# A change to a kernel

A Trainium2 kernel in raw Bass. Each change is traced through the code before it is run; then its result is given, and at the end why.

## The inputs

From the reference program:

~~~python
kernel_name = 'mk_early_fusion_d1_tok_img1024_r4_230333'
~~~

The reference program's inputs, by name, type and shape:

~~~text
x: float32 [64, 3, 96, 96]
txt: float32 [64, 32, 256]
L0_tok_W_lin: float32 [256, 768]
L0_tok_b_lin: float32 [256]
L0_tok_class_token: float32 [1, 1, 256]
L0_tok_position_embeddings: float32 [1, 37, 256]
L0_attn_W_dq: float32 [256, 64]
L0_attn_W_uq: float32 [64, 256]
L0_attn_q_ln_g: float32 [64]
L0_attn_q_ln_b: float32 [64]
L0_attn_W_dkv: float32 [256, 64]
L0_attn_W_ukv: float32 [64, 512]
L0_attn_kv_ln_g: float32 [64]
L0_attn_kv_ln_b: float32 [64]
L0_attn_W_o: float32 [256, 256]
L0_ffn_w12: float32 [8, 1024, 256]
L0_ffn_w3: float32 [8, 256, 512]
L0_ffn_gate_w: float32 [8, 256]
~~~

## The kernel

This version passes the check below. Parts that the changes do not touch are left out, as marked.

~~~python
import concourse.bass as bass
from concourse import mybir
from contextlib import ExitStack
P = 128
BATCH, IMG, TXT = 64, 36, 32
S = 1 + IMG + TXT
TOKENS = BATCH * S
TOKEN_TILES = -(-TOKENS // P)
PADDED = TOKEN_TILES * P
D = 256
F = 768
FK = F // P
DK = D // P
IMG_TOKENS = BATCH * IMG
PER_TILE = P // IMG
EMB = PER_TILE * IMG
IMG_TILES = -(-BATCH // PER_TILE)
HEADS, DH = 16, 16
GROUPS = 4
UNITS = HEADS // GROUPS
PAIR = 2 * S
PROJ = D // 4
E = 8
TOP = 2
HID = 512
HK = HID // P
TILES = (TOKENS * TOP - E) // P + E
SLOTS = TILES * P
REC = D + 4
REC_ID, REC_SLOT, REC_P1, REC_P2 = D, D + 1, D + 2, D + 3
OUT_ROWS = TOKENS + P
EPS = 1e-5
MASKED = -1e30
def build(nc, patches, txt, w_lin, b_lin, cls, pos, w_down, gamma, beta, w_uq, w_ukv, w_o, w12, w3, gate, out):
    fp32 = mybir.dt.float32
    i32 = mybir.dt.int32
    ALU = mybir.AluOpType
    ACT = mybir.ActivationFunctionType
    AX = mybir.AxisListType
    h_rows = nc.dram_tensor("h_rows", [PADDED, D], fp32, kind="Internal").ap()
    slot_rows = nc.dram_tensor("slot_rows", [SLOTS, REC], fp32, kind="Internal").ap()
    ctx = ExitStack()
    with ctx:
        sems = {}
        def sem(name):
            sems[name] = ctx.enter_context(nc.semaphore(name))
            return sems[name]
        def sb(stack, name, shape, dt=fp32):
            return stack.enter_context(nc.sbuf_tensor(name, shape, dt))
        def ps(stack, name, shape, dt=fp32):
            return stack.enter_context(nc.psum_tensor(name, shape, dt))
        rows = sb(ctx, "rows", [P, TOKEN_TILES, REC])
        scores_all = sb(ctx, "scores_all", [P, TOKEN_TILES, E])
        ident = sb(ctx, "ident", [P, P])
        consts_ready = sem("consts_ready")
        pads_cleared = sem("pads_cleared")
        until_gate(nc, sb, ps, sem, locals())
        route_and_experts(nc, ctx, sb, ps, sem, locals())
def until_gate(nc, sb, ps, sem, env):
    with ExitStack() as ctx:
        w_down_sb = sb(ctx, "w_down_sb", [P, DK, P])
        gamma_sb = sb(ctx, "gamma_sb", [P, 1])
        beta_sb = sb(ctx, "beta_sb", [P, 1])
        w_qk = sb(ctx, "w_qk", [P, UNITS, P])
        w_v = sb(ctx, "w_v", [P, D])
        w_o_sb = sb(ctx, "w_o_sb", [P, DK, D])
        gate_sb = sb(ctx, "gate_sb", [P, DK, E])
        minus_half = sb(ctx, "minus_half", [P, 2])
        c_t = sb(ctx, "c_t", [P, PADDED])
        o_t = sb(ctx, "o_t", [P, DK, PADDED])
        k_diag = sb(ctx, "k_diag", [P, UNITS, GROUPS, PAIR])
        v_sb = [sb(ctx, f"v_sb{n}", [S, HEADS, DH + 1]) for n in range(2)]
        env = {**env, **locals()}
        embed(nc, sb, ps, sem, env)
        compress(nc, sb, ps, sem, env)
        attention(nc, sb, ps, sem, env)
        output(nc, sb, ps, sem, env)
def after(eng, semaphore, value):
    if not (isinstance(value, int) and value <= 0):
        eng.wait_ge(semaphore, value)
def run_steps(eng, body, head, end, total):
    def peeled(n, count):
        body(n, n % 2, lambda k: 0 <= n - k < count)
    for n in range(head):
        peeled(n, total)
    with eng.Fori(0, (end - head) // 2) as i:
        for j in range(2):
            body(i * 2 + (head + j), (head + j) % 2, lambda k: True)
    return peeled
def parity_count(unit, s, par):
    return 16 * unit * (s // 2 + 1) if isinstance(s, int) else (s - par + 2) * (8 * unit)
def row_of(rows, t):
    if isinstance(t, int):
        return rows[:, t, 0:D]
    return rows[:, bass.ds(t, 1), 0:D].rearrange("p a d -> p (a d)")
def embed(nc, sb, ps, sem, env):
    ALU = env["ALU"]
    patches, txt, h_rows, slot_rows, ident = (env[n] for n in ("patches", "txt", "h_rows", "slot_rows", "ident"))
    w_down_sb, gamma_sb, beta_sb, w_qk, w_v, w_o_sb, gate_sb, minus_half, o_t, k_diag, v_sb = (
        env[n] for n in ("w_down_sb", "gamma_sb", "beta_sb", "w_qk", "w_v", "w_o_sb", "gate_sb", "minus_half",
                         "o_t", "k_diag", "v_sb"))
    out, consts_ready, pads_cleared = env["out"], env["consts_ready"], env["pads_cleared"]
    by_batch = h_rows[0:TOKENS, :].rearrange("(b s) d -> b s d", s=S)
    with ExitStack() as ctx:
        w_lin_sb = sb(ctx, "w_lin_sb", [P, FK, D])
        patch_sb = [sb(ctx, f"patch_sb{n}", [P, FK, EMB]) for n in range(2)]
        emb_sb = [sb(ctx, f"emb_sb{n}", [EMB, D]) for n in range(2)]
        base_sb = sb(ctx, "base_sb", [EMB, D])
        img_pos_sb = sb(ctx, "img_pos_sb", [EMB, D])
        cls_sb = sb(ctx, "cls_sb", [BATCH, D])
        cls_pos_sb = sb(ctx, "cls_pos_sb", [BATCH, D])
        zero_rows = sb(ctx, "zero_rows", [P, REC])
        ps_emb = [ps(ctx, f"ps_emb{n}", [P, 512])[0:EMB, 0:D] for n in range(2)]
        patch_in = [sem(f"patch_in{n}") for n in range(2)]
        w_lin_in, small_in, base_in = sem("w_lin_in"), sem("small_in"), sem("base_in")
        emb_mm, emb_added = sem("emb_mm"), sem("emb_added")
        emb_stored = [sem(f"emb_stored{n}") for n in range(2)]
        base_ready, rows_laid, zeros_made = sem("base_ready"), sem("rows_laid"), sem("zeros_made")
        SMALL = 8
        block = ctx.enter_context(nc.Block())
        def batches(t):
            return min(PER_TILE, BATCH - t * PER_TILE)
        @block.sync
        def _(sp):
            sp.dma_start(w_lin_sb[:, :, :], env["w_lin"].rearrange("(k p) d -> p k d", p=P)).then_inc(w_lin_in, 16)
            for t in range(IMG_TILES):
                n = batches(t) * IMG
                if t >= 2:
                    sp.wait_ge(emb_mm, t - 1)
                sp.dma_start(patch_sb[t % 2][:, :, 0:n],
                             patches[:, t * EMB:t * EMB + n].rearrange("(k p) n -> p k n", p=P)
                             ).then_inc(patch_in[t % 2], 16)
                if t == 1:
                    sp.dma_start(w_down_sb[:, :, :],
                                 env["w_down"].rearrange("(k p) d -> p k d", p=P)).then_inc(small_in, 16)
                    sp.dma_start(gamma_sb[:, :], env["gamma"]).then_inc(small_in, 16)
                    sp.dma_start(beta_sb[:, :], env["beta"]).then_inc(small_in, 16)
                    sp.wait_ge(zeros_made, 1)
                    spread = w_qk[:, :, :].rearrange("p u (g d) -> p (u g) d", g=GROUPS)
                    sp.dma_start(spread[0:PROJ, :, 0:DH],
                                 env["w_uq"].rearrange("p (h d) -> p h d", d=DH)).then_inc(small_in, 16)
                    sp.dma_start(spread[PROJ:P, :, 0:DH],
                                 env["w_ukv"][:, 0:D].rearrange("p (h d) -> p h d", d=DH)).then_inc(small_in, 16)
                    sp.dma_start(w_v[PROJ:P, :], env["w_ukv"][:, D:2 * D]).then_inc(small_in, 16)
                    sp.dma_start(w_o_sb[:, :, :],
                                 env["w_o"].rearrange("(k p) d -> p k d", p=P)).then_inc(small_in, 16)
                    sp.dma_start(gate_sb[:, :, :],
                                 env["gate"].rearrange("(k p) e -> p k e", p=P)).then_inc(small_in, 16)
            sp.wait_ge(small_in, 16 * SMALL)
        @block.gpsimd
        def _(pool):
            pool.memset(w_qk[:, :, :], 0.0).then_inc(zeros_made, 1)
            pool.memset(zero_rows[:, :], 0.0).then_inc(zeros_made, 1)
            pool.memset(minus_half[:, :], -0.5).then_inc(consts_ready, 1)
            for n in range(2):
                pool.memset(v_sb[n][:, :, :], 1.0).then_inc(consts_ready, 1)
            pool.memset(k_diag[:, :, :, :], 0.0).then_inc(consts_ready, 1)
            pool.memset(o_t[:, :, TOKENS:PADDED], 0.0).then_inc(consts_ready, 1)
            pool.memset(ident[:, :], 0.0).then_inc(consts_ready, 1)
            pool.wait_ge(consts_ready, 6)
            pool.affine_select(out=ident[:, :], in_=ident[:, :], compare_op=ALU.not_equal, fill=1.0, base=0,
                               pattern=[[-1, P]], channel_multiplier=1).then_inc(consts_ready, 1)
            pool.wait_ge(zeros_made, 2)
            for t in range(0, TILES, 4):
                pool.dma_start(slot_rows[t * P:(t + 4) * P, :].rearrange("(n p) c -> p n c", p=P),
                               zero_rows[:, :].unsqueeze(1).to_broadcast([P, 4, REC])).then_inc(pads_cleared, 16)
            pool.dma_start(out[PADDED:OUT_ROWS, :], zero_rows[0:OUT_ROWS - PADDED, 0:D]).then_inc(pads_cleared, 16)
            pool.dma_start(h_rows[TOKENS:PADDED, :], zero_rows[0:PADDED - TOKENS, 0:D]).then_inc(pads_cleared, 16)
            pool.wait_ge(pads_cleared, 16 * (TILES // 4 + 2))
        @block.scalar
        def _(act):
            act.dma_start(base_sb[:, :], env["b_lin"].to_broadcast([EMB, D])).then_inc(base_in, 16)
            for n in range(PER_TILE):
                act.dma_start(img_pos_sb[n * IMG:(n + 1) * IMG, :], env["pos"][1:1 + IMG, :]).then_inc(base_in, 16)
            act.dma_start(cls_sb[:, :], env["cls"].to_broadcast([BATCH, D])).then_inc(base_in, 16)
            act.dma_start(cls_pos_sb[:, :], env["pos"][0:1, :].to_broadcast([BATCH, D])).then_inc(base_in, 16)
            act.dma_start(by_batch[:, 1 + IMG:S, :], txt.rearrange("(b t) d -> b t d", t=TXT)).then_inc(rows_laid, 16)
            act.wait_ge(base_ready, 2)
            act.dma_start(by_batch[:, 0, :], cls_sb[:, :]).then_inc(rows_laid, 16)
            for t in range(IMG_TILES):
                act.wait_ge(emb_added, t + 1)
                for n in range(batches(t)):
                    act.dma_start(by_batch[t * PER_TILE + n, 1:1 + IMG, :],
                                  emb_sb[t % 2][n * IMG:(n + 1) * IMG, :]).then_inc(emb_stored[t % 2], 16)
            act.wait_ge(rows_laid, 32)
            for n in range(2):
                act.wait_ge(emb_stored[n], 16 * sum(batches(t) for t in range(n, IMG_TILES, 2)))
        @block.vector
        def _(dve):
            dve.wait_ge(base_in, 16 * (PER_TILE + 3))
            dve.tensor_tensor(base_sb[:, :], base_sb[:, :], img_pos_sb[:, :], ALU.add).then_inc(base_ready, 1)
            dve.tensor_tensor(cls_sb[:, :], cls_sb[:, :], cls_pos_sb[:, :], ALU.add).then_inc(base_ready, 1)
            dve.wait_ge(base_ready, 2)
            for t in range(IMG_TILES):
                n = batches(t) * IMG
                dve.wait_ge(emb_mm, t + 1)
                if t >= 2:
                    dve.wait_ge(emb_stored[t % 2], 16 * PER_TILE * (t // 2))
                dve.tensor_tensor(emb_sb[t % 2][0:n, :], ps_emb[t % 2][0:n, :], base_sb[0:n, :],
                                  ALU.add).then_inc(emb_added, 1)
        @block.tensor
        def _(pe):
            pe.wait_ge(w_lin_in, 16)
            for t in range(IMG_TILES):
                n = batches(t) * IMG
                pe.wait_ge(patch_in[t % 2], 16 * (t // 2 + 1))
                if t >= 2:
                    pe.wait_ge(emb_added, t - 1)
                for k in range(FK):
                    mm = pe.matmul(ps_emb[t % 2][0:n, :], patch_sb[t % 2][:, k, 0:n], w_lin_sb[:, k, :],
                                   start=(k == 0), stop=(k == FK - 1))
                mm.then_inc(emb_mm, 1)
def compress(nc, sb, ps, sem, env):
    ALU, ACT = env["ALU"], env["ACT"]
    h_rows, rows, ident, minus_half, w_down_sb, gamma_sb, beta_sb, c_t = (
        env[n] for n in ("h_rows", "rows", "ident", "minus_half", "w_down_sb", "gamma_sb", "beta_sb", "c_t"))
    with ExitStack() as ctx:
        stats1 = sb(ctx, "stats1", [P, 6])
        mv1 = sb(ctx, "mv1", [P, 2])
        rstd1 = sb(ctx, "rstd1", [P, 1])
        h_in = [sb(ctx, f"h_in{n}", [P, D]) for n in range(2)]
        xn = [sb(ctx, f"xn{n}", [P, D]) for n in range(2)]
        xn_t = [sb(ctx, f"xn_t{n}", [P, DK, P]) for n in range(2)]
        stats_c = sb(ctx, "stats_c", [P, 2, 6])
        mv_c = sb(ctx, "mv_c", [P, 2, 2])
        rstd_c = sb(ctx, "rstd_c", [P, 2])
        cn = [sb(ctx, f"cn{n}", [P, P]) for n in range(2)]
        ps_xt = [ps(ctx, f"ps_xt{n}", [P, 512])[:, 0:D].rearrange("p (k s) -> p k s", k=DK) for n in range(2)]
        ps_down = [ps(ctx, f"ps_down{n}", [P, 512])[:, 0:P] for n in range(2)]
        ps_ct = [ps(ctx, f"ps_ct{n}", [P, 512])[:, 0:P] for n in range(2)]
# ... lines 231 to 238 left out
        N = TOKEN_TILES
        HEAD, ALL = 5, N + 3
        END = HEAD + (N - HEAD) // 2 * 2
        block = ctx.enter_context(nc.Block())
        def run(eng, body):
            peeled = run_steps(eng, body, HEAD, END, N)
            for s in range(END, ALL):
                peeled(s, N)
        @block.sync
        def _(sp):
            def body(s, par, active):
                if active(0):
                    after(sp, xn_ready, s - 1)
                    after(sp, h_kept, s - 1)
                    src = h_rows[s * P:(s + 1) * P, :] if isinstance(s, int) else h_rows[bass.ds(s * P, P), :]
                    sp.dma_start(h_in[par][:, :], src).then_inc(loaded[par], 16)
            run(sp, body)
        @block.gpsimd
        def _(pool):
            def body(s, par, active):
                if active(0):
                    pool.wait_ge(mv1_done, s + 1)
                    after(pool, xn_ready, s)
                    pool.tensor_tensor(rstd1[:, :], mv1[:, 1:2], minus_half[:, 0:1], ALU.pow).then_inc(rstd1_done, 1)
                if active(2):
                    pool.wait_ge(mv_c_done, s - 1)
                    after(pool, cn_ready, s - 2)
                    pool.tensor_tensor(rstd_c[:, :], mv_c[:, :, 1], minus_half[:, :], ALU.pow).then_inc(rstd_c_done, 1)
                if active(0):
                    pool.wait_ge(rstd1_done, s + 1)
                    pool.tensor_copy(row_of(rows, s), h_in[par][:, :]).then_inc(h_kept, 1)
            run(pool, body)
        @block.scalar
        def _(act):
            def body(s, par, active):
                if active(3):
                    act.wait_ge(ct_done, s - 2)
                    b = s - 3
                    dst = c_t[:, b * P:(b + 1) * P] if isinstance(b, int) else c_t[:, bass.ds(b * P, P)]
                    act.activation(dst, ps_ct[1 - par], ACT.Identity, bias=beta_sb[:, 0:1],
                                   scale=gamma_sb[:, 0:1]).then_inc(ct_copied, 1)
                if active(1):
                    act.wait_ge(xt_done, s)
                    after(act, down_done, s - 2)
                    act.activation(xn_t[1 - par][:, :, :], ps_xt[1 - par], ACT.Copy).then_inc(xt_copied, 1)
            run(act, body)
        @block.tensor
        def _(pe):
            def body(s, par, active):
                if active(2):
                    pe.wait_ge(xt_copied, s - 1)
                    after(pe, cn_ready, s - 3)
                    for k in range(DK):
                        mm = pe.matmul(ps_down[par], xn_t[par][:, k, :], w_down_sb[:, k, :], start=(k == 0),
                                       stop=(k == DK - 1))
                    mm.then_inc(down_done, 1)
                if active(3):
                    pe.wait_ge(cn_ready, s - 2)
                    after(pe, ct_copied, s - 4)
                    pe.transpose(ps_ct[1 - par], cn[1 - par][:, :], ident[:, :]).then_inc(ct_done, 1)
                if active(1):
                    pe.wait_ge(xn_ready, s)
                    after(pe, xt_copied, s - 2)
                    for k in range(DK):
                        mm = pe.transpose(ps_xt[1 - par][:, k, :], xn[1 - par][:, k * P:(k + 1) * P], ident[:, :])
                    mm.then_inc(xt_done, 1)
            run(pe, body)
        @block.vector
        def _(dve):
            def body(s, par, active):
                if active(1):
                    dve.wait_ge(rstd1_done, s)
                    after(dve, xt_done, s - 2)
                    dve.tensor_scalar(xn[1 - par][:, :], h_in[1 - par][:, :], mv1[:, 0:1], rstd1[:, 0:1], ALU.subtract,
                                      ALU.mult).then_inc(xn_ready, 1)
                if active(3):
                    dve.wait_ge(rstd_c_done, s - 2)
                    after(dve, ct_done, s - 4)
                    for n in range(2):
                        last = dve.tensor_scalar(cn[1 - par][:, n * PROJ:(n + 1) * PROJ],
                                                 ps_down[1 - par][:, n * PROJ:(n + 1) * PROJ], mv_c[:, n, 0:1],
                                                 rstd_c[:, n:n + 1], ALU.subtract, ALU.mult)
                    last.then_inc(cn_ready, 1)
                if active(0):
                    dve.wait_ge(loaded[par], parity_count(1, s, par))
                    dve.bn_stats(stats1[:, :], h_in[par][:, :]).then_inc(stats1_done, 1)
                if active(2):
                    dve.wait_ge(down_done, s - 1)
                    dve.bn_stats(stats_c[:, 0, :], ps_down[par][:, 0:PROJ])
                if active(0):
                    dve.wait_ge(stats1_done, s + 1)
                if active(2):
                    dve.bn_stats(stats_c[:, 1, :], ps_down[par][:, PROJ:P]).then_inc(stats_c_done, 1)
                if active(0):
                    dve.bn_aggr(mv1[:, :], stats1[:, :]).then_inc(aggr1, 1)
                    dve.wait_ge(aggr1, s + 1)
                if active(2):
                    dve.wait_ge(stats_c_done, s - 1)
                if active(0):
                    dve.tensor_scalar(mv1[:, 1:2], mv1[:, 1:2], EPS, None, ALU.add).then_inc(mv1_done, 1)
                if active(2):
                    for n in range(2):
                        stat = dve.bn_aggr(mv_c[:, n, :], stats_c[:, n, :])
                    stat.then_inc(aggr_c, 1)
                    dve.wait_ge(aggr_c, s - 1)
                    dve.tensor_scalar(mv_c[:, :, 1], mv_c[:, :, 1], EPS, None, ALU.add).then_inc(mv_c_done, 1)
            run(dve, body)
def attention(nc, sb, ps, sem, env):
    ALU, ACT, AX = env["ALU"], env["ACT"], env["AX"]
    w_qk, w_v, c_t, o_t, k_diag, v_sb, ident = (
        env[n] for n in ("w_qk", "w_v", "c_t", "o_t", "k_diag", "v_sb", "ident"))
    with ExitStack() as ctx:
        c_pair = sb(ctx, "c_pair", [P, PAIR])
        q_t = sb(ctx, "q_t", [P, UNITS, PAIR])
        scores = [sb(ctx, f"scores{n}", [S, HEADS, S]) for n in range(2)]
        probs = [sb(ctx, f"probs{n}", [S, HEADS, S]) for n in range(2)]
        zeros_out = sb(ctx, "zeros_out", [S, HEADS, S])
        row_max = sb(ctx, "row_max", [S, HEADS])
        p_t = [sb(ctx, f"p_t{n}", [S, GROUPS * S]) for n in range(2)]
        inv_sum = sb(ctx, "inv_sum", [S, HEADS])
        o_norm = sb(ctx, "o_norm", [S, HEADS, DH])
        ps_scores = ps(ctx, "ps_scores", [P, UNITS, 512])
        ps_pt = [ps(ctx, f"ps_pt{n}", [P, 512]) for n in range(2)]
        ps_out = ps(ctx, "ps_out", [P, 512])
        ps_mixed = ps(ctx, "ps_mixed", [P, 512])
        ps_o = ps_out[0:S, 0:HEADS * (DH + 1)].rearrange("p (h d) -> p h d", h=HEADS)
        ps_v = ps_mixed[0:S, 0:D]
        ps_ot = ps_mixed[:, D:D + DK * S].rearrange("p (k s) -> p k s", k=DK)
        pair_ready = sem("pair_ready")
        qk_done, qk_copied = sem("qk_done"), sem("qk_copied")
        v_done, v_copied = sem("v_done"), sem("v_copied")
        scores_done, scores_copied, causal_done = sem("scores_done"), sem("scores_copied"), sem("causal_done")
        zero_marked, zero_masked, max_done, shifted, exp_done = (
            sem("zero_marked"), sem("zero_masked"), sem("max_done"), sem("shifted"), sem("exp_done"))
        pt_done, pt_copied, pv_unit = sem("pt_done"), sem("pt_copied"), sem("pv_unit")
        inv_done, o_ready, ot_done, ot_copied = sem("inv_done"), sem("o_ready"), sem("ot_done"), sem("ot_copied")
        HEAD, END, ALL = 6, BATCH, BATCH + 4
        block = ctx.enter_context(nc.Block())
        def run(eng, body):
            peeled = run_steps(eng, body, HEAD, END, BATCH)
            for s in range(END, ALL):
                peeled(s, BATCH)
        @block.gpsimd
        def _(pool):
            masked = pool.to_reg(MASKED)
            def body(s, par, active):
                if active(0) and par == 0:
                    after(pool, v_done, s)
                    src = c_t[:, s * S:s * S + PAIR] if isinstance(s, int) else c_t[:, bass.ds(s * S, PAIR)]
                    pool.tensor_copy(c_pair[:, :], src).then_inc(pair_ready, 2)
                if active(1):
                    copied = s if isinstance(s, int) else pool.to_reg(s)
                    pool.wait_ge(env["consts_ready"], 7)
                    pool.wait_ge(scores_copied, copied)
                    sc = scores[1 - par]
                    pool.affine_select(out=sc[:, :, :], in_=sc[:, :, :], compare_op=ALU.is_ge, fill=masked, base=0,
                                       pattern=[[0, HEADS], [-1, S]], channel_multiplier=1).then_inc(causal_done, 1)
            run(pool, body)
        @block.scalar
        def _(act):
            def body(s, par, active):
                if active(1):
                    act.wait_ge(scores_done, s)
                    after(act, shifted, s - 2)
                    act.activation(scores[1 - par][:, :, :].rearrange("p (u g) s -> p u (g s)", u=UNITS),
                                   ps_scores[0:S, :, 0:GROUPS * S], ACT.Copy).then_inc(scores_copied, 1)
                if active(4):
                    b = s - 4
                    act.wait_ge(ot_done, s - 3)
                    dst = o_t[:, :, b * S:(b + 1) * S] if isinstance(b, int) else o_t[:, :, bass.ds(b * S, S)]
                    act.activation(dst, ps_ot, ACT.Copy).then_inc(ot_copied, 1)
                def copy_turned(u):
                    n = (s - 3) * UNITS + u
                    act.wait_ge(pt_done, n + 1)
                    after(act, pv_unit, n - 1)
                    act.activation(p_t[u % 2][:, :], ps_pt[u % 2][0:S, 0:GROUPS * S], ACT.Copy).then_inc(pt_copied, 1)
                if active(3):
                    for u in range(UNITS):
                        copy_turned(u)
                if active(0) and par == 0:
                    act.wait_ge(qk_done, s + 2)
                    act.activation(q_t[:, :, :].rearrange("p (a u) s -> p a (u s)", a=2), ps_scores[:, 0:2, 0:2 * PAIR],
                                   ACT.Copy)
                    for g in range(GROUPS):
                        part = slice(32 * g, 32 * g + 32)
                        copy = act.activation(k_diag[part, :, g, :].rearrange("p (a u) s -> p a u s", a=2),
                                              ps_scores[part, 2:4, 0:2 * PAIR].rearrange("p a (u s) -> p a u s", u=2),
                                              ACT.Copy)
                    copy.then_inc(qk_copied, 2)
                if active(1):
                    act.wait_ge(v_done, s)
                    after(act, pv_unit, (s - 2) * UNITS)
                    act.activation(v_sb[1 - par][:, :, 0:DH], ps_v.rearrange("p (h d) -> p h d", h=HEADS),
                                   ACT.Copy).then_inc(v_copied, 1)
                if active(2):
                    act.wait_ge(shifted, s - 1)
                    act.activation(probs[par][:, :, :], probs[par][:, :, :], ACT.Exp,
                                   scale=float(DH) ** -0.5).then_inc(exp_done, 1)
            run(act, body)
        @block.tensor
        def _(pe):
            def body(s, par, active):
                if active(1):
                    pe.wait_ge(qk_copied, s + par)
                    after(pe, scores_copied, s - 1)
                    at = (1 - par) * S
                    for u in range(UNITS):
                        mm = pe.matmul(ps_scores[0:S, u, 0:GROUPS * S], q_t[:, u, at:at + S],
                                       k_diag[:, u, :, at:at + S], start=True, stop=True)
                    mm.then_inc(scores_done, 1)
                if active(4):
                    pe.wait_ge(o_ready, s - 3)
                    after(pe, v_copied, min(s - 1, BATCH) if isinstance(s, int) else s - 1)
                    for k in range(DK):
                        mm = pe.transpose(ps_ot[:, k, :],
                                          o_norm[:, k * (P // DH):(k + 1) * (P // DH), :].rearrange("p h d -> p (h d)"),
                                          ident[0:S, 0:S])
                    mm.then_inc(ot_done, 1)
                def turn(u):
                    n = (s - 3) * UNITS + u
                    if u == 0:
                        pe.wait_ge(exp_done, s - 2)
                    after(pe, pt_copied, n - 1)
                    for g in range(GROUPS):
                        mm = pe.transpose(ps_pt[u % 2][0:S, g * S:(g + 1) * S], probs[1 - par][:, u * GROUPS + g, :],
                                          ident[0:S, 0:S])
                    mm.then_inc(pt_done, 1)
                def times_v(u):
                    n = (s - 3) * UNITS + u
                    if u == 0:
                        pe.wait_ge(v_copied, s - 2)
                        after(pe, o_ready, s - 3)
                    pe.wait_ge(pt_copied, n + 1)
                    for g in range(GROUPS):
                        mm = pe.matmul(ps_o[:, u * GROUPS + g, :], p_t[u % 2][:, g * S:(g + 1) * S],
                                       v_sb[1 - par][:, u * GROUPS + g, :], start=True, stop=True)
                    mm.then_inc(pv_unit, 1)
                if active(3):
                    turn(0)
                    turn(1)
                if active(1):
                    after(pe, v_copied, s - 1)
                    after(pe, ot_copied, s - 3)
                    at = (1 - par) * S
                    pe.matmul(ps_v, c_pair[PROJ:P, at:at + S], w_v[PROJ:P, :], start=True, stop=True).then_inc(v_done, 1)
                if active(3):
                    times_v(0)
                    turn(2)
                    times_v(1)
                    turn(3)
                if active(0) and par == 0:
                    pe.wait_ge(pair_ready, s + 2)
                    after(pe, scores_copied, s)
                    for n, part in ((0, slice(0, PROJ)), (1, slice(PROJ, P))):
                        for u in range(UNITS):
                            mm = pe.matmul(ps_scores[:, 2 * n + u // 2, (u % 2) * PAIR:(u % 2 + 1) * PAIR],
                                           w_qk[part, u, :], c_pair[part, :], start=True, stop=True)
                    mm.then_inc(qk_done, 2)
                if active(3):
                    times_v(2)
                    times_v(3)
            run(pe, body)
        @block.vector
        def _(dve):
            def body(s, par, active):
                if active(4):
                    dve.wait_ge(pv_unit, (s - 3) * UNITS)
                    dve.reciprocal(inv_sum[:, :], ps_o[:, :, DH]).then_inc(inv_done, 1)
                if active(2):
                    dve.wait_ge(causal_done, s - 1)
                    dve.tensor_scalar(zeros_out[:, :, :], scores[par][:, :, :], 0.0, MASKED, ALU.is_equal,
                                      ALU.mult).then_inc(zero_marked, 1)
                if active(4):
                    dve.wait_ge(inv_done, s - 3)
                    after(dve, ot_done, s - 4)
                    dve.tensor_tensor(o_norm[:, :, :], ps_o[:, :, 0:DH],
                                      inv_sum[:, :].unsqueeze(2).to_broadcast([S, HEADS, DH]),
                                      ALU.mult).then_inc(o_ready, 1)
                if active(2):
                    dve.wait_ge(zero_marked, s - 1)
                    dve.tensor_tensor(scores[par][:, :, :], scores[par][:, :, :], zeros_out[:, :, :],
                                      ALU.add).then_inc(zero_masked, 1)
                    dve.wait_ge(zero_masked, s - 1)
                    dve.tensor_reduce(row_max[:, :], scores[par][:, :, :], AX.X, ALU.max).then_inc(max_done, 1)
                    dve.wait_ge(max_done, s - 1)
                    after(dve, pt_done, (s - 3) * UNITS)
                    dve.tensor_tensor(probs[par][:, :, :], scores[par][:, :, :],
                                      row_max[:, :].unsqueeze(2).to_broadcast([S, HEADS, S]),
                                      ALU.subtract).then_inc(shifted, 1)
            run(dve, body)
def output(nc, sb, ps, sem, env):
    ALU, ACT = env["ALU"], env["ACT"]
    out, rows, scores_all, ident, minus_half, w_o_sb, gate_sb, o_t = (
        env[n] for n in ("out", "rows", "scores_all", "ident", "minus_half", "w_o_sb", "gate_sb", "o_t"))
    with ExitStack() as ctx:
        o_tile = [sb(ctx, f"o_tile{n}", [P, DK, P]) for n in range(2)]
        h_out = [sb(ctx, f"h_out{n}", [P, D]) for n in range(2)]
        stats2 = sb(ctx, "stats2", [P, 6])
        mv2 = sb(ctx, "mv2", [P, 2])
        rstd2 = sb(ctx, "rstd2", [P, 1])
        xn2 = [sb(ctx, f"xn2{n}", [P, D]) for n in range(2)]
        xn2_t = [sb(ctx, f"xn2_t{n}", [P, DK, P]) for n in range(2)]
        ps_wo = [ps(ctx, f"ps_wo{n}", [P, 512])[:, 0:D] for n in range(2)]
        ps_x2t = [ps(ctx, f"ps_x2t{n}", [P, 512])[:, 0:D].rearrange("p (k s) -> p k s", k=DK) for n in range(2)]
        ps_gate = [ps(ctx, f"ps_gate{n}", [P, 512])[:, 0:E] for n in range(2)]
        o_ready, wo_done, h_out_ready = sem("o_tile_ready"), sem("wo_done"), sem("h_out_ready")
        h_stored = [sem(f"h_stored{n}") for n in range(2)]
        stats2_done, aggr2, mv2_done, rstd2_done = (
            sem("stats2_done"), sem("aggr2"), sem("mv2_done"), sem("rstd2_done"))
        xn2_ready, row_kept = sem("xn2_ready"), sem("row_kept")
        x2t_done, x2t_copied, gate_done, gate_copied = (
            sem("x2t_done"), sem("x2t_copied"), sem("gate_done"), sem("gate_copied"))
        N = TOKEN_TILES
        HEAD, ALL = 5, N + 3
        END = HEAD + (N - HEAD) // 2 * 2
        block = ctx.enter_context(nc.Block())
        def run(eng, body):
            peeled = run_steps(eng, body, HEAD, END, N)
            for s in range(END, ALL):
                peeled(s, N)
        @block.sync
        def _(sp):
            def body(s, par, active):
                if active(1):
                    sp.wait_ge(h_out_ready, s)
                    b = s - 1
                    dst = out[b * P:(b + 1) * P, :] if isinstance(b, int) else out[bass.ds(b * P, P), :]
                    sp.dma_start(dst, h_out[1 - par][:, :]).then_inc(h_stored[1 - par], 16)
            run(sp, body)
            for n in range(2):
                sp.wait_ge(h_stored[n], 16 * len(range(n, N, 2)))
        @block.gpsimd
        def _(pool):
            def body(s, par, active):
                if active(1):
                    pool.wait_ge(mv2_done, s)
                    after(pool, xn2_ready, s - 1)
                    pool.tensor_tensor(rstd2[:, :], mv2[:, 1:2], minus_half[:, 0:1], ALU.pow).then_inc(rstd2_done, 1)
                if active(2):
                    pool.wait_ge(xn2_ready, s - 1)
                    pool.tensor_copy(row_of(rows, s - 2), xn2[par][:, :]).then_inc(row_kept, 1)
            run(pool, body)
        @block.scalar
        def _(act):
            def body(s, par, active):
                if active(0):
                    after(act, wo_done, s - 1)
                    src = o_t[:, :, s * P:(s + 1) * P] if isinstance(s, int) else o_t[:, :, bass.ds(s * P, P)]
                    act.activation(o_tile[par][:, :, :], src, ACT.Copy).then_inc(o_ready, 1)
                if active(3):
                    act.wait_ge(x2t_done, s - 2)
                    after(act, gate_done, s - 4)
                    act.activation(xn2_t[1 - par][:, :, :], ps_x2t[1 - par], ACT.Copy).then_inc(x2t_copied, 1)
            run(act, body)
        @block.tensor
        def _(pe):
            def body(s, par, active):
                if active(0):
                    pe.wait_ge(o_ready, s + 1)
                    after(pe, h_out_ready, s - 1)
                    for k in range(DK):
                        mm = pe.matmul(ps_wo[par], o_tile[par][:, k, :], w_o_sb[:, k, :], start=(k == 0),
                                       stop=(k == DK - 1))
                    mm.then_inc(wo_done, 1)
                if active(2):
                    pe.wait_ge(xn2_ready, s - 1)
                    after(pe, x2t_copied, s - 3)
                    for k in range(DK):
                        mm = pe.transpose(ps_x2t[par][:, k, :], xn2[par][:, k * P:(k + 1) * P], ident[:, :])
                    mm.then_inc(x2t_done, 1)
                if active(3):
                    pe.wait_ge(x2t_copied, s - 2)
                    after(pe, gate_copied, s - 4)
                    for k in range(DK):
                        mm = pe.matmul(ps_gate[1 - par], xn2_t[1 - par][:, k, :], gate_sb[:, k, :], start=(k == 0),
                                       stop=(k == DK - 1))
                    mm.then_inc(gate_done, 1)
            run(pe, body)
        @block.vector
        def _(dve):
            def body(s, par, active):
                if active(1):
                    b = s - 1
                    dve.wait_ge(wo_done, s)
                    after(dve, h_stored[1 - par], 16 * (b // 2) if isinstance(b, int) else (b - (1 - par)) * 8)
                    dve.tensor_tensor(h_out[1 - par][:, :], ps_wo[1 - par], row_of(rows, b),
                                      ALU.add).then_inc(h_out_ready, 1)
                if active(2):
                    dve.wait_ge(rstd2_done, s - 1)
                    after(dve, x2t_done, s - 3)
                    after(dve, row_kept, s - 3)
                    dve.tensor_scalar(xn2[par][:, :], h_out[par][:, :], mv2[:, 0:1], rstd2[:, 0:1], ALU.subtract,
                                      ALU.mult).then_inc(xn2_ready, 1)
                if active(1):
                    dve.wait_ge(h_out_ready, s)
                    dve.bn_stats(stats2[:, :], h_out[1 - par][:, :]).then_inc(stats2_done, 1)
                    dve.wait_ge(stats2_done, s)
                if active(3):
                    b = s - 3
                    dve.wait_ge(gate_done, b + 1)
                    dst = (scores_all[:, b, :] if isinstance(b, int)
                           else scores_all[:, bass.ds(b, 1), :].rearrange("p a e -> p (a e)"))
                    dve.tensor_copy(dst, ps_gate[1 - par]).then_inc(gate_copied, 1)
                if active(1):
                    dve.bn_aggr(mv2[:, :], stats2[:, :]).then_inc(aggr2, 1)
                    dve.wait_ge(aggr2, s)
                    dve.tensor_scalar(mv2[:, 1:2], mv2[:, 1:2], EPS, None, ALU.add).then_inc(mv2_done, 1)
            run(dve, body)
def route_and_experts(nc, outer, sb, ps, sem, env):
# ... lines 648 to 650 left out
    NT = TOKEN_TILES
    ctx = ExitStack()
    with ctx:
# ... lines 654 to 656 left out
        before = sb(ctx, "before", [P, P])
# ... lines 658 to 712 left out
        HEAD, END, ALL = 4, TILES, TILES + 2
        block = ctx.enter_context(nc.Block())
        @block.gpsimd
        def _(pool):
            pool.iota(token_i[:, :], pattern=[[P, NT]], base=1, channel_multiplier=1).then_inc(made, 1)
            pool.iota(iota_i[:, 0:E], pattern=[[-1, E]], base=E, channel_multiplier=0).then_inc(made, 1)
            pool.iota(iota_i[:, E:E + TILES], pattern=[[1, TILES]], base=0, channel_multiplier=0).then_inc(made, 1)
            pool.iota(iota_i[:, P - 1:P], pattern=[[0, 1]], base=0, channel_multiplier=1).then_inc(made, 1)
            pool.memset(ones[:, :], 1.0).then_inc(made, 1)
            pool.wait_ge(made, 5)
            pool.affine_select(out=before[:, :], in_=ones[:, :], compare_op=ALU.is_gt, fill=0.0, base=0,
                               pattern=[[1, P]], channel_multiplier=-1).then_inc(made, 1)
            pool.wait_ge(slots_ready, 1)
            for b in range(NT):
                real = min(P, TOKENS - b * P)
                for n in range(TOP):
                    pool.indirect_dma_start(
                        out=slot_rows[:, :],
                        out_offset=bass.IndirectOffsetOnAxis(ap=slot_i[0:real, n, b:b + 1], axis=0),
                        in_=rows[0:real, b, :], in_offset=None, bounds_check=SLOTS - 1).then_inc(scattered, 16)
            last_row = pool.to_reg(OUT_ROWS - 1)
            def body(s, par, active):
                if active(2):
                    t = s - 2
                    added = 16 * t if isinstance(t, int) else pool.to_reg(t * 16)
                    done = t + 1 if isinstance(t, int) else pool.to_reg(t + 1)
                    pool.wait_ge(slots_ready, 1)
                    after(pool, y_added, added)
                    pool.wait_ge(y_ready, done)
                    pool.wait_ge(dest_known, done)
                    pool.indirect_dma_start(
                        out=out[:, :], out_offset=bass.IndirectOffsetOnAxis(ap=dest[par][:, 0:1], axis=0),
                        in_=y_sb[par][:, :], in_offset=None, bounds_check=last_row,
                        compute_op=ALU.add).then_inc(y_added, 16)
            peeled = run_steps(pool, body, HEAD, END, TILES)
            for s in range(END, ALL):
                peeled(s, TILES)
            pool.wait_ge(y_added, 16 * TILES)
        @block.sync
        def _(sp):
            sp.wait_ge(scattered, 16 * NT * TOP)
            def body(s, par, active):
                if active(0):
                    after(sp, xt_done, s - 1)
                    after(sp, dest_known, s - 1)
                    after(sp, weight_known, s - 1)
                    src = slot_rows[s * P:(s + 1) * P, :] if isinstance(s, int) else slot_rows[bass.ds(s * P, P), :]
                    sp.dma_start(x_in[par][:, :], src).then_inc(x_loaded[par], 16)
            peeled = run_steps(sp, body, HEAD, END, TILES)
# ... lines 762 to 764 left out
            def link(ins):
                links[0] += 1
                ins.then_inc(chain, 1)
                dve.wait_ge(chain, links[0])
            def per_expert(ap):
                return ap.unsqueeze(2).to_broadcast([P, NT, E])
# ... lines 771 to 862 left out
        def _(act):
            for e in range(E):
                act.dma_start(W12[:, e * DK * 2 * HID:(e + 1) * DK * 2 * HID].rearrange("p (k h) -> p k h", k=DK),
                              env["w12"][e].rearrange("(k p) h -> p k h", p=P)).then_inc(weights_in, 16)
                act.dma_start(W3[:, e * HK * D:(e + 1) * HK * D].rearrange("p (c d) -> p c d", c=HK),
                              env["w3"][e].rearrange("(c p) d -> p c d", p=P)).then_inc(weights_in, 16)
            act.wait_ge(gap_ready, 1)
            act.activation(small[:, :], small[:, :], ACT.Exp).then_inc(gap_exp, 1)
            def body(s, par, active):
                if active(0):
                    act.wait_ge(xt_done, s + 1)
                    after(act, h_done, s - 1)
                    act.activation(x_t[par][:, :, :], ps_xt[:, :, :], ACT.Copy).then_inc(xt_copied, 1)
                if active(2):
                    act.wait_ge(ht_done, s - 1)
                    act.activation(hidden_t[0][:, :, :], ps_ht[:, :, :], ACT.Copy).then_inc(ht_copied, 1)
                if active(1):
                    act.wait_ge(h_done, s)
                    after(act, hidden_ready, s - 1)
                    act.activation(gated[:, :], ps_h[1 - par][:, 0, :], ACT.Silu).then_inc(silu_done, 1)
            peeled = run_steps(act, body, HEAD, END, TILES)
            for s in range(END, ALL):
                peeled(s, TILES)
        @block.tensor
        def _(pe):
            pe.wait_ge(both_ready, 1)
            pe.wait_ge(made, 6)
            choice = both[:, :, :].rearrange("p b e -> p (b e)")
            pe.matmul(ps_prefix, before[:, :], choice, start=True, stop=True)
            pe.matmul(ps_total, ones[:, :], choice, start=True, stop=True).then_inc(prefix_done, 1)
            pe.wait_ge(slots_ready, 1)
            pe.wait_ge(tile_expert_ready, 1)
            pe.wait_ge(weights_in, 16 * 2 * E)
            def body(s, par, active):
                if active(0):
                    pe.wait_ge(x_loaded[par], 16 * (s // 2 + 1) if isinstance(s, int) else (s - par + 2) * 8)
                    after(pe, xt_copied, s)
                    for k in range(DK):
                        mm = pe.transpose(ps_xt[:, k, :], x_in[par][:, k * P:(k + 1) * P], ident[:, :])
                    mm.then_inc(xt_done, 1)
                if active(2):
                    pe.wait_ge(hidden_ready, s - 1)
                    for c in range(HK):
                        mm = pe.transpose(ps_ht[:, c, :], hidden[par][:, c * P:(c + 1) * P], ident[:, :])
                    mm.then_inc(ht_done, 1)
                if active(1):
                    t = s - 1
                    e = expert_of(t)
                    pe.wait_ge(xt_copied, t + 1)
                    after(pe, hidden_ready, t - 1)
                    for half in range(2):
                        for k in range(DK):
                            mm = pe.matmul(ps_h[1 - par][:, half, :], x_t[1 - par][:, k, :],
                                           W12[:, bass.ds(e * (DK * 2 * HID) + (k * 2 + half) * HID, HID)],
                                           start=(k == 0), stop=(k == DK - 1))
                    mm.then_inc(h_done, 1)
                if active(2):
                    t = s - 2
                    e = expert_of(t)
                    pe.wait_ge(ht_copied, t + 1)
                    after(pe, y_ready, t)
                    for c in range(HK):
                        mm = pe.matmul(ps_y[:, 0:D], hidden_t[0][:, c, :],
                                       W3[:, bass.ds(e * (HK * D) + c * D, D)],
                                       start=(c == 0), stop=(c == HK - 1))
                    mm.then_inc(y_done, 1)
            def expert_of(t):
                at = tile_expert_i[0:1, t:t + 1] if isinstance(t, int) else tile_expert_i[0:1, bass.ds(t, 1)]
                return pe.value_load(at, min_val=0, max_val=E - 1)
            peeled = run_steps(pe, body, HEAD, END, TILES)
            for s in range(END, ALL):
                peeled(s, TILES)
def kernel(**inputs):
# ... lines 936 to 962 left out
    args = {k: nc.dram_tensor(k, v.shape, mb.dt.from_np(v.dtype), kind="ExternalInput").ap() for k, v in arrays.items()}
    out = nc.dram_tensor("out", [OUT_ROWS, D], mb.dt.float32, kind="ExternalOutput").ap()
# ... lines 965 to 968 left out
~~~

## The check

Each version is built for the chip and then run in the instruction-level simulator with its race detector on. The run must end, and the outputs must be finite and agree with the reference within bounds. A version can fail by a data race, a semaphore race, a deadlock, NaN or inf, wrong values, a read of memory that it has not written, or a refusal by the build. The simulator fills memory that was never written with NaN and refuses most reads of bytes that still belong to an earlier tile. The race detector takes semaphore waits and drains, with what follows from them, as order. Queue order serves between TensorE's matmuls and transposes, except in the row-tile case below; on another engine it does not order a compute instruction's write after an earlier compute instruction's read, whatever the distance. It also counts as data races, when nothing orders them, two engines on one PSUM bank and 32-partition quadrant, reads included; two matmuls from different row tiles of one tiling mode into one bank and quadrant; and two Pool instructions in which different Q7 cores both read or both write the same 16 partitions, the cores being counted from each operand's start partition. A wait on an engine's compute instruction covers its earlier compute instructions. Most reads of SBUF or PSUM bytes last written under another tensor's name are refused, padding included.

## Change 1, to the kernel above

~~~diff
--- before.py
+++ after.py
@@ -61,7 +61,7 @@
         w_down_sb = sb(ctx, "w_down_sb", [P, DK, P])
         gamma_sb = sb(ctx, "gamma_sb", [P, 1])
         beta_sb = sb(ctx, "beta_sb", [P, 1])
-        w_qk = sb(ctx, "w_qk", [P, UNITS, P])
+        w_qk = [sb(ctx, f"w_qk{n}", [P, UNITS, P]) for n in range(2)]
         w_v = sb(ctx, "w_v", [P, D])
         w_o_sb = sb(ctx, "w_o_sb", [P, DK, D])
         gate_sb = sb(ctx, "gate_sb", [P, DK, E])
@@ -135,11 +135,11 @@
                                  env["w_down"].rearrange("(k p) d -> p k d", p=P)).then_inc(small_in, 16)
                     sp.dma_start(gamma_sb[:, :], env["gamma"]).then_inc(small_in, 16)
                     sp.dma_start(beta_sb[:, :], env["beta"]).then_inc(small_in, 16)
-                    sp.wait_ge(zeros_made, 1)
-                    spread = w_qk[:, :, :].rearrange("p u (g d) -> p (u g) d", g=GROUPS)
-                    sp.dma_start(spread[0:PROJ, :, 0:DH],
+                    sp.wait_ge(zeros_made, 3)
+                    spread = [w[:, :, :].rearrange("p u (g d) -> p (u g) d", g=GROUPS) for w in w_qk]
+                    sp.dma_start(spread[0][0:PROJ, :, 0:DH],
                                  env["w_uq"].rearrange("p (h d) -> p h d", d=DH)).then_inc(small_in, 16)
-                    sp.dma_start(spread[PROJ:P, :, 0:DH],
+                    sp.dma_start(spread[1][PROJ:P, :, 0:DH],
                                  env["w_ukv"][:, 0:D].rearrange("p (h d) -> p h d", d=DH)).then_inc(small_in, 16)
                     sp.dma_start(w_v[PROJ:P, :], env["w_ukv"][:, D:2 * D]).then_inc(small_in, 16)
                     sp.dma_start(w_o_sb[:, :, :],
@@ -149,7 +149,9 @@
             sp.wait_ge(small_in, 16 * SMALL)
         @block.gpsimd
         def _(pool):
-            pool.memset(w_qk[:, :, :], 0.0).then_inc(zeros_made, 1)
+            for w in w_qk:
+                pool.memset(w[:, :, :], 0.0).then_inc(zeros_made, 1)
+            pool.memset(w_v[0:PROJ, :], 0.0).then_inc(zeros_made, 1)
             pool.memset(zero_rows[:, :], 0.0).then_inc(zeros_made, 1)
             pool.memset(minus_half[:, :], -0.5).then_inc(consts_ready, 1)
             for n in range(2):
@@ -160,7 +162,7 @@
             pool.wait_ge(consts_ready, 6)
             pool.affine_select(out=ident[:, :], in_=ident[:, :], compare_op=ALU.not_equal, fill=1.0, base=0,
                                pattern=[[-1, P]], channel_multiplier=1).then_inc(consts_ready, 1)
-            pool.wait_ge(zeros_made, 2)
+            pool.wait_ge(zeros_made, 4)
             for t in range(0, TILES, 4):
                 pool.dma_start(slot_rows[t * P:(t + 4) * P, :].rearrange("(n p) c -> p n c", p=P),
                                zero_rows[:, :].unsqueeze(1).to_broadcast([P, 4, REC])).then_inc(pads_cleared, 16)
@@ -398,7 +400,7 @@
         def _(act):
             def body(s, par, active):
                 if active(1):
-                    act.wait_ge(scores_done, s)
+                    act.wait_ge(scores_done, s * UNITS)
                     after(act, shifted, s - 2)
                     act.activation(scores[1 - par][:, :, :].rearrange("p (u g) s -> p u (g s)", u=UNITS),
                                    ps_scores[0:S, :, 0:GROUPS * S], ACT.Copy).then_inc(scores_copied, 1)
@@ -438,14 +440,23 @@
         @block.tensor
         def _(pe):
             def body(s, par, active):
-                if active(1):
-                    pe.wait_ge(qk_copied, s + par)
-                    after(pe, scores_copied, s - 1)
+                def score(u):
                     at = (1 - par) * S
+                    if u == 0:
+                        pe.wait_ge(qk_copied, s + par)
+                        after(pe, scores_copied, s - 1)
+                    pe.matmul(ps_scores[0:S, u, 0:GROUPS * S], q_t[:, u, at:at + S], k_diag[:, u, :, at:at + S],
+                              start=True, stop=True).then_inc(scores_done, 1)
+                def project(n):
+                    if n == 0:
+                        pe.wait_ge(pair_ready, s + 2)
+                        after(pe, scores_copied, s)
                     for u in range(UNITS):
-                        mm = pe.matmul(ps_scores[0:S, u, 0:GROUPS * S], q_t[:, u, at:at + S],
-                                       k_diag[:, u, :, at:at + S], start=True, stop=True)
-                    mm.then_inc(scores_done, 1)
+                        mm = pe.matmul(ps_scores[:, 2 * n + u // 2, (u % 2) * PAIR:(u % 2 + 1) * PAIR],
+                                       w_qk[n][:, u, :], c_pair[:, :], start=True, stop=True)
+                    mm.then_inc(qk_done, 1)
+                if active(1):
+                    score(0)
                 if active(4):
                     pe.wait_ge(o_ready, s - 3)
                     after(pe, v_copied, min(s - 1, BATCH) if isinstance(s, int) else s - 1)
@@ -475,28 +486,32 @@
                     mm.then_inc(pv_unit, 1)
                 if active(3):
                     turn(0)
+                if active(1):
+                    score(1)
+                if active(3):
                     turn(1)
+                if active(1):
+                    score(2)
+                if active(3):
+                    times_v(0)
+                    turn(2)
+                if active(1):
+                    score(3)
                 if active(1):
                     after(pe, v_copied, s - 1)
                     after(pe, ot_copied, s - 3)
                     at = (1 - par) * S
-                    pe.matmul(ps_v, c_pair[PROJ:P, at:at + S], w_v[PROJ:P, :], start=True, stop=True).then_inc(v_done, 1)
-                if active(3):
-                    times_v(0)
-                    turn(2)
+                    pe.matmul(ps_v, c_pair[:, at:at + S], w_v[:, :], start=True, stop=True).then_inc(v_done, 1)
+                if active(3):
                     times_v(1)
                     turn(3)
+                    times_v(2)
                 if active(0) and par == 0:
-                    pe.wait_ge(pair_ready, s + 2)
-                    after(pe, scores_copied, s)
-                    for n, part in ((0, slice(0, PROJ)), (1, slice(PROJ, P))):
-                        for u in range(UNITS):
-                            mm = pe.matmul(ps_scores[:, 2 * n + u // 2, (u % 2) * PAIR:(u % 2 + 1) * PAIR],
-                                           w_qk[part, u, :], c_pair[part, :], start=True, stop=True)
-                    mm.then_inc(qk_done, 2)
-                if active(3):
-                    times_v(2)
+                    project(0)
+                if active(3):
                     times_v(3)
+                if active(0) and par == 0:
+                    project(1)
             run(pe, body)
         @block.vector
         def _(dve):
~~~

### Trace

**Step 1. The hunks in order.**
- `w_qk` becomes a list of two `[P, UNITS, P]` SBUF tensors, adding 4·128·4 = 2048 bytes per partition.
- SP waits for `zeros_made` 3 instead of 1. The w_uq DMA goes to `spread[0]` on partitions 0..63, and the w_ukv DMA goes to `spread[1]` on partitions 64..127.
- Pool clears both `w_qk` tensors and `w_v[0:PROJ, :]`, with one increment of `zeros_made` each. Its later wait rises from 2 to 4.
- ACT waits for `scores_done` at `s * UNITS` instead of `s`.
- PE gains `score(u)` (one matmul into bank u of `ps_scores`, +1) and `project(n)` (four matmuls into banks 2n and 2n+1, `qk_done` +1), both with K = 128.
- PE order within a step changes: the scores are interleaved with `turn` and `times_v`, `ps_v` uses all 128 rows, and the two projections surround `times_v(3)`.

**Step 2. Are the new weights fully written before they are read?**
The Pool increments run: `w_qk0` 1, `w_qk1` 2, `w_v[0:64]` 3, `zero_rows` 4. SP's `sp.wait_ge(zeros_made, 3)` therefore follows both `w_qk` clears and the `w_v` clear, and only then do the DMAs overwrite parts of them. The `w_v[PROJ:P, :]` DMA covers the other 64 partitions. `small_in` still counts eight DMAs: w_down, gamma, beta, w_uq, w_ukv keys, w_v, w_o and gate, and `16 * SMALL` matches. Pool's `wait_ge(zeros_made, 4)` covers `zero_rows`, which its own DMAs read. The initialisation is complete.

**Step 3. Does K = 128 change the values?**
`w_qk[0]` has zeros on rows 64..127 and `w_qk[1]` has zeros on rows 0..63, so each product keeps only its own half of `c_pair`. `w_v` is zero on rows 0..63. `pool.tensor_copy(c_pair[:, :], src)` writes all 128 partitions from `c_t`, so no NaN is multiplied by a zero as long as `c_t` is finite, which it had to be before. The output shapes are 128×138 per projection and 69×256 for `ps_v`. Two projections share a bank at columns 0..137 and 138..275, which is under 512. The operands are SBUF inputs and a PSUM output, which the Trainium skill's PSUM page allows for TensorE.

**Step 4. Space.**
The growth is 2048 bytes. The persistent tensors before attention come to about 111 KB and attention's own to about 28 KB, far below roughly 208 KiB usable. Nothing is refused there.

**Step 5. Do the `qk_done` counts agree?**
At s = 0, `project(0)` gives 1 and `project(1)` gives 2, and ACT waits for s + 2 = 2. At s = 2 they give 3 and 4, and ACT waits for 4. The first increment alone never meets the wait, and both come from PE in order. `project(0)` at s = 2 waits `scores_copied` ≥ 2, which is the copy of the step's own scores, so `ps_scores` has been drained before it is overwritten. The counts agree.

**Step 6. Do the `scores_done` counts agree?**
Step 1 brings 4, step 2 brings 8, step 3 brings 12. ACT asks for 4, 8, 12. The totals fit, provided PE can issue all four scores of step s before it needs anything that ACT does after that wait. Is that so?

**Step 7. Steps 0 to 2 by hand.**
- s = 0: PE runs only the projections after `pair_ready` 2. ACT copies q and k, bringing `qk_copied` to 2.
- s = 1: `score(0)` needs `qk_copied` 1 + 1 = 2 (par is 1), which holds; `scores_copied` 0 is skipped. Scores 1, 2, 3 follow, since `active(3)` is false. `scores_done` is 4, and ACT copies. `ps_v` raises `v_done` to 1, and ACT brings `v_copied` to 1.
- s = 2: `score(0)` needs `qk_copied` 2 and `scores_copied` 1, both reached. `scores_done` is 8, and ACT copies, raising `scores_copied` to 2. `ps_v` needs `v_copied` 1. Pool needs `v_done` 2 before refilling `c_pair`, and the projections follow. ACT copies q and k (`qk_copied` 4), v, and then runs the first exp once `shifted` is 1, so `exp_done` is 1.

No cycle exists here. ACT's rewrite of `q_t` and `k_diag` at s = 2 comes after its wait for `scores_done` 8, so the score matmuls that read them are finished.

**Step 8. Step 3 on PE.**
The order is `score(0)`, `turn(0)`, `score(1)`, `turn(1)`, `score(2)`, `times_v(0)`, `turn(2)`, `score(3)`.
- `score(0)`: `qk_copied` ≥ 3 + 1 = 4, and `scores_copied` ≥ 2. Both hold. `scores_done` becomes 9.
- `turn(0)`: n = 0, `exp_done` ≥ 1 holds. `pt_done` becomes 1.
- `score(1)`: `scores_done` 10.
- `turn(1)`: n = 1, and `after` with value 0 emits no wait. `pt_done` becomes 2.
- `score(2)`: `scores_done` 11.
- `times_v(0)`: `v_copied` ≥ 1 holds, `o_ready` 0 is skipped, then `pe.wait_ge(pt_copied, n + 1)` asks for `pt_copied` ≥ 1.

**Step 9. Who raises `pt_copied` to 1?**
Only ACT's `copy_turned(0)` at s = 3, because `active(3)` is false in every earlier step. ACT's body for s = 3 begins with `act.wait_ge(scores_done, s * UNITS)`, that is 12, ahead of `copy_turned`. The count stands at 11. The twelfth increment is `score(3)`, placed after `times_v(0)` and `turn(2)` on PE. A wait holds the instructions behind it on the same engine's stream. The Trainium skill's TensorE page lets PE pull only weight loads ahead, while matmuls stay in program order, so `score(3)` cannot overtake.

The cycle is closed: PE waits for `pt_copied` 1, which ACT gives after `scores_done` 12, which PE gives after that wait.

**Step 10. Can another engine break it?**
`scores_done` is incremented only in `score`, and `pt_copied` only in `copy_turned`. DVE and Pool touch neither. Before the change all four scores were issued at the head of the step, ahead of any `times_v`, so the same ACT order had no such loop. Step 3 is peeled, since HEAD is 6, and it is certainly executed.

**Step 11. The remaining moved parts.**
`ps_v` still waits `v_copied` s − 1 and `ot_copied` s − 3 for the shared `ps_mixed` bank. `times_v(2)` ahead of `project(0)` touches `ps_out`, a different bank from `ps_scores`. `times_v(0)` keeps its `v_copied` and `o_ready` waits. Scores fill banks 0..3 of `ps_scores` only after `scores_copied` s − 1, and for odd s after the q/k copy through `qk_copied`, so no other engine reads those banks meanwhile. No race shows up before the stop.

**Step 12. Weighing.**
The weight split, counts and bank use hold up. The one fault is the circular wait at the first step where `active(1)` and `active(3)` meet, s = 3, and it is met on every schedule. The forecast is that PE stands at `times_v(0)` and ACT at `scores_done` 12, and the run never ends.

Verdict before the run: it deadlocks (chance of passing: 2 in 100).

### Result

The version deadlocked.

~~~text
DeadlockException: Deadlock detected!
simulate(): machine quiescent with 46 timeline(s) still parked — deadlock:
  core 0 I-1007: parked on SemWait { wait: SyncWait { sync_type: semaphore, id: 138, ant_name: Some("scores_copied"), wait_mode: sem_ge_imm, wait_value: Some(3), wait_reg: None }, receive_overhead_ns: 35 }
  core 0 I-1071: parked on SemWait { wait: SyncWait { sync_type: semaphore, id: 137, ant_name: Some("scores_done"), wait_mode: sem_ge_imm, wait_value: Some(12), wait_reg: None }, receive_overhead_ns: 4 }
  core 0 I-1358: parked on SemWait { wait: SyncWait { sync_type: semaphore, id: 146, ant_name: Some("pt_copied"), wait_mode: sem_ge_imm, wait_value: Some(1), wait_reg: None }, receive_overhead_ns: 29 }
[cut]
~~~

## Trying a fix

Step 9 found this loop: I-1071 is ACT at `scores_done` 12, and I-1358 is PE's `times_v(0)` at `pt_copied` 1. I-1007, at `scores_copied` 3, is Pool waiting behind ACT. The message is cut there. `score(3)` has to precede `times_v(0)`.

~~~diff
--- before.py
+++ after.py
@@ -493,9 +493,8 @@
                 if active(1):
                     score(2)
+                    score(3)
                 if active(3):
                     times_v(0)
                     turn(2)
-                if active(1):
-                    score(3)
                 if active(1):
                     after(pe, v_copied, s - 1)
~~~

All four scores now precede the first PE wait that needs a copy ACT makes after `scores_done` `s * UNITS`. `turn(0)` and `turn(1)` need only counts from earlier steps. The later `qk_done` loop is open too, since ACT's four `copy_turned` calls precede its q/k copy. Counts and space stay unchanged. The remaining risk is a race in the moved projections or a fault the stop at step 3 hid; neither appears in the waits. Chance of passing: 91 in 100.

The patched version passed the check.

The run confirms that the wait loop is gone and that the remaining lines pass together; the patched version was not run on a chip. The patch cures the fault. It gives up one piece of the interleaving: `score(3)` now directly follows `score(2)`, not `turn(2)`. ScalarE's order is another place to mend: `copy_turned(0)` and `copy_turned(1)` could precede its score copy, which this run did not test.

## Why change 1 failed

The deciding rule comes from the code and the message: two waits on different engines never end when each can be met only by an instruction queued behind the other. In the passing kernel the four score matmuls stood ahead of every `times_v`, so ScalarE's order was harmless. A chip would hang too (not run). The Trainium skill's hang page names unsatisfiable waits.

The trace in hindsight. The forecast was right. Step 9 decided it, and step 8 supplied the order. The sums recount: growth of 2048 bytes, about 111 KB of lasting tensors and about 28 KB for attention. The result settles that the run stops at s = 3. The doubts about weights, K = 128 values and `qk_done` are settled for the simulator by the patched version, which keeps those lines and passes; the order of the matmuls is settled only with `score(3)` moved.

To carry over. When a producer's instructions are split and spread among others that wait on a second engine, while that engine still waits for their full count, list both engines' orders for the first step in which all parts are active. Check that no two waits each need an increment queued behind the other.
